# A change to a kernel

A Trainium2 kernel in raw Bass. Each change is traced through the code before it is run; then its result is given, and at the end why.

## The inputs

From the reference program:

~~~python
kernel_name = 'mk_prb_d1_jaxref_r8_b8db9f'
~~~

The reference program's inputs, by name, type and shape:

~~~text
L0_attn_x: float32 [4, 512, 256]
L0_attn_Wq: float32 [256, 256]
L0_attn_Wk: float32 [256, 16]
L0_attn_Wv: float32 [256, 16]
L0_attn_Wo: float32 [256, 256]
L0_attn_bo: float32 [256]
L0_ffn_router_w: float32 [256, 64]
L0_ffn_router_bias: float32 [64]
L0_ffn_wg: float32 [64, 256, 64]
L0_ffn_wu: float32 [64, 256, 64]
L0_ffn_wd: float32 [64, 64, 256]
L0_ffn_swg: float32 [2, 256, 256]
L0_ffn_swu: float32 [2, 256, 256]
L0_ffn_swd: float32 [2, 256, 256]
~~~

## The kernel

This version passes the check below. Parts that the changes do not touch are left out, as marked.

~~~python
import itertools
from contextlib import ExitStack
import numpy as np
import concourse.bass as bass
from concourse import mybir
B, L, D = 4, 512, 256
H, HD = 16, 16
ROT = HD // 4
WINDOW = 64
ROPE_BASE = 10000.0
MASKED = -1.0e9
E, F, TOPK = 64, 64, 4
S, HS = 2, 256
P = 128
NT = B * L // P
TPB = L // P
NC = D // P
QB = P // WINDOW
NBLK = NT * TOPK + E - 1
NQK = (H + 1) * HD
NPROJ = NQK + HD + E
# ... lines 22 to 26 left out
QROWS = 16
# ... lines 28 to 36 left out
def layout_constants():
# ... lines 38 to 63 left out
    for first in (True, False):
        e = np.zeros((2 * EDGE, NQG, P), np.float32)
        for u in range(NQG):
            lo = u % (WINDOW // QROWS) * QROWS
            e[:EDGE, u] = key[None, :] == lo + 1 + r[:, None]
            e[EDGE:, u] = key[None, :] == lo + 1 + WINDOW + r[:, None]
            none = (key <= lo) | (key >= lo + WINDOW + QROWS) | (first & (u < WINDOW // QROWS) & (key < WINDOW))
            e[:, u, none] = 0.0
            e[0, u, none] = e[EDGE, u, none] = 1.0
        edges.append(e.reshape(2 * EDGE, NQG * P))
    edge_rows = np.ascontiguousarray(np.concatenate([sees] + edges, 1))
    pack = lambda d: ({n: a.shape[1] for n, a in d.items()}, np.concatenate([np.asarray(a, np.float32) for a in d.values()], 1))
    w32, a32 = pack(f32)
    w16, a16 = pack(b16)
    to_b16 = lambda a: ((a.view(np.uint32) + 0x8000) >> 16).astype(np.uint16)
    return (w32, a32), (w16, to_b16(a16)), to_b16(edge_rows)
SEMAPHORES = (
    "x0 x1 x2 x3 edges c32 router wproj c16 bias scattered wsh wshd wo v1_0 v1_1 v1_2 v1_3 placed0 placed1 bo base_stored "
    "w0 w1 w2 w3 w4 w5 w6 w7 wdn acc0 acc1 acc2 acc3 xrow0 xrow1 xrow2 xrow3 xrow4 xrow5 xrow6 xrow7 y0 y1 y2 y3 y4 y5 out "
    "x_T logits proj q_T k_T by_query max_T by_key weighted o_T a_T shared projected g_T up down "
    "totals ranked expert_row attended "
    "root xT_out logit proj_qk expo q_part q_out exp aT th gT_out silu y_out "
    "stats moments var scaled rs normed biased route member totals_read rank_read slots rows "
    "q_left diag wslice shifted gate k_out k_near o_out max mpart max_out rden a_tok ah hs h y_out_dve expert_read with_x based sum "
    "v_fill fill prep roped k_split weights x_bo "
).split() + [f"fetched{T}" for T in range(NT - 1)] + [f"last_fetched{k}" for k in range(TOPK)]
# ... lines 90 to 105 left out
def build(nc, x, Wq, Wk, Wv, Wo, bo, router_w, router_bias, wg, wu, wd, swg, swu, swd, c32, c16, edges, w32, w16, out):
# ... lines 107 to 115 left out
    psum = ctx.enter_context(nc.psum_tensor("bank", [P, 8 * 512], f32))
    bank = [psum[:, i * 512:(i + 1) * 512] for i in range(8)]
# ... lines 118 to 120 left out
    wdn = sb("wdn", [P, E // 2 * D])
    xall = sb("xall", [P, NT * TOPK * D])
# ... lines 123 to 129 left out
    unread = sb("unread", [P, 1])
# ... lines 131 to 134 left out
    ident, identb = k32["ident"], k16["identb"]
# ... lines 136 to 146 left out
    diag, onesf = brow[:, 0:P], brow[:, P:2 * P]
    erow = sm.take(P)
    EG = 8
# ... lines 150 to 163 left out
    wproj = ar.take(NC * NPROJ).rearrange("p (c n) -> p c n", c=NC)
# ... lines 165 to 195 left out
    NX, NB, NY, NW = 8, 3, 6, 4
# ... lines 197 to 201 left out
    sg = [rg.take(P) for _ in range(NB)]
    yb = [rg.take(D) for _ in range(NY)]
    aTb = rg.take(NC * P).rearrange("p (c n) -> p c n", c=NC)
    ob = rg.take(D)
    XB = NT * TOPK
    x_half = [xall[:, c * P:] for c in range(NC)]
    wall_v = wall[:, :].rearrange("p (e n) -> p e n", n=WE)
    wdn_v = wdn[:, :].rearrange("p (j d) -> p j d", d=D)
    GN = GT * P
    af = Region(xall)
    wsh = af.take(NC * 2 * S * HS).rearrange("p (c g n f) -> p c g n f", c=NC, g=2, n=S)
    wshd = af.take(FC * D).rearrange("p (k d) -> p k d", k=FC)
    LATE_AT = af.o // D + E - 1
    acc = af.take(NT * D).rearrange("p (t d) -> p t d", t=NT)
    ACC_AT = af.o // D + E - 1
    hs = [af.take(FC * GN).rearrange("p (k n) -> p k n", k=FC) for _ in range(2)]
    th, ah = [af.take(GN) for _ in range(2)], [af.take(GN) for _ in range(2)]
    yk = wall[:, 0:NT * TOPK * D].rearrange("p (t k d) -> p t k d", t=NT, k=TOPK)
    out_t = out.rearrange("b (t p) d -> (b t) p d", p=P)
    small_bank = bank[6]
    small16 = small_bank[:, :].bitcast(bf16)
    rows = lambda w: w.rearrange("(p c) n -> p c n", c=NC)
    PER_T = QB * 2
    LOADS = {"wproj": 3 * 16, "wsh": 2 * S * 16, "wo": 4 * 16, "w": 2 * NC * 16, "wdn": E // EG * 16}
    XT = lambda T: (T + 1) * PER_T
    last_fill = 1 + 2 + 2
    def shared_units():
        for g in range(NT // GT + 1):
            for k in range(FC):
                if g < NT // GT:
# ... lines 232 to 241 stand in the diff
    late_tile = lambda T, i: LATE_TILES[T][i] if T < len(LATE_TILES) else ()
    proj_bank = lambda T: bank[(5, 7, 4, 6)[T] if T < TPB else (5, 7)[T % 2] if T < 2 * TPB else 7]
    BUSY = 22
    on_dve = lambda i: i < XB and i % 3 == 2
    N_Y_ACT = sum(not on_dve(i) for i in range(NBLK))
    def y_copied(i):
# ... lines 248 to 254 stand in the diff
        def wide_free():
            if wide_reader:
                sem, n = wide_reader[-1]
                pe.wait_ge(sem, n)
        def small_free():
            if small_reader:
                sem, n = small_reader[-1]
                pe.wait_ge(sem, n)
        def transpose_x(T):
# ... lines 264 to 269 left out
            pe.transpose(bank[T % 2][:, 0:P], x_n[b][:, t, 0::NC], ident)
            pe.transpose(bank[T % 2][:, P:2 * P], x_n[b][:, t, 1::NC], ident).then_inc(s["x_T"], 1)
# ... lines 272 to 284 left out
        def project(T):
            if T == 0:
                pe.wait_ge(s["wproj"], LOADS["wproj"])
# ... lines 288 to 295 left out
            ins.then_inc(s["proj"], 1)
        def stack(T, i):
# ... lines 298 to 300 left out
            if i == 0:
                pe.wait_ge(s["q_part"], 3 * T + 3)
            if T == 0 and i == 0:
                pe.wait_ge(s["proj_qk"], TPB)
            if T or i:
                pe.wait_ge(s["q_out"], 2 * T + i)
# ... lines 307 to 309 left out
            ins.then_inc(s["q_T"], 1)
        def stack_k(T):
            pe.wait_ge(s["k_split"], T // TPB + 1)
            small_free()
            pe.transpose(small16[0:SROWS + MROWS, 0:P], ktok[:, T, :], identb).then_inc(s["k_T"], 1)
            small_reader.append((s["k_out"], T + 1))
        def maxima(T, w):
            if w == 0:
                pe.wait_ge(s["k_near"], T + 1)
                pe.wait_ge(s["q_out"], 2 * T + 2)
            if T == 0 and w == 0:
                pe.wait_ge(s["edges"], 3 * 16)
            for e in range(2):
                n = PER_T * T + 2 * w + e
                if n >= 2:
                    pe.wait_ge(s["max"], n - 1)
                for i in range(4):
                    u, g = 4 * w + 2 * e + i // 2, i % 2
                    at = u % 4 * QROWS + 1
                    ins = pe.matmul(bank[e][:, i * NEAR:(i + 1) * NEAR],
                                    qS[0:KROWS, T % NQ, u, 8 * g:8 * g + 8, :].rearrange("p h q -> p (h q)"),
                                    kN[0:KROWS, near_of(T), u, at:at + NEAR], start=True, stop=True)
                ins.then_inc(s["by_query"], 1)
        def place(T):
            pe.wait_ge(s["mpart"], 2 * T + 2)
            small_free()
            pe.transpose(small16[0:MROWS * H, 0:P], negmax[T % 2].rearrange("p m n -> p (m n)"),
                         identb).then_inc(s["max_T"], 1)
            small_reader.append((s["max_out"], T + 1))
        def scores(T, w, e):
            n = PER_T * T + 2 * w + e
            if w == 0 and e == 0:
                pe.wait_ge(s[f"placed{T % 2}"], (T // 2 + 1) * MROWS * 16)
            if n == 0:
                pe.wait_ge(s["rank_read"], 2)
            if n >= 2:
                pe.wait_ge(s["exp"], n - 1)
            for i in range(2):
                u = 4 * w + 2 * e + i
                ins = pe.matmul(bank[2 + e][:, i * 256:(i + 1) * 256], kN[0:KROWS, near_of(T), u, :],
                                qS[0:KROWS, T % NQ, u, :, :].rearrange("p h q -> p (h q)"), start=True, stop=True)
            ins.then_inc(s["by_key"], 1)
        def weigh(T, w):
            n = QB * T + w
            pe.wait_ge(s["exp"], 2 * n + 2)
            if w == 1:
                v = v0[:, T, :]
            else:
                v = v1[:, T, :]
                if T % TPB == 0:
                    pe.wait_ge(s[f"v1_{T // TPB}"], 32)
                if T:
                    pe.wait_ge(s["o_out"], T)
                else:
                    pe.wait_ge(s["proj_qk"], 2 * TPB - 1)
            by_head = probs[n % 2].rearrange("p (u h q) -> p u h q", u=4, h=H)
            for j in range(4):
                ins = pe.matmul(bank[5][32 * j:32 * j + 32, w * 256:(w + 1) * 256], v,
                                by_head[:, :, 4 * j:4 * j + 4, :].rearrange("p u h q -> p u (h q)"), start=True, stop=True)
            ins.then_inc(s["weighted"], 1)
        def tokens(T):
            pe.wait_ge(s["o_out"], T + 1)
            small_free()
            for g in range(4):
                ins = pe.transpose(small_bank[:, g * P:(g + 1) * P], oT[:, g, :], ident)
            ins.then_inc(s["o_T"], 1)
            small_reader.append((s["a_tok"], T + 1))
        def attention(T):
            pe.wait_ge(s["a_tok"], T + 1)
            for c in range(NC):
                ins = pe.transpose(small_bank[:, c * P:(c + 1) * P], a_tok[:, c * P:(c + 1) * P], ident)
            ins.then_inc(s["a_T"], 1)
            small_reader.append((s["aT"], T + 1))
        def project_out(T):
            if T == 0:
                pe.wait_ge(s["wo"], LOADS["wo"])
            pe.wait_ge(s["aT"], T + 1)
            wide_free()
            for c in range(NC):
                ins = pe.matmul(bank[7][:, 0:D], aTb[:, c, :], wo_sb[:, c, :], start=c == 0, stop=c == NC - 1)
            ins.then_inc(s["attended"], 1)
            wide_reader.append((s["with_x"], T + 1))
        def totals():
            small_free()
            for i in range(2):
                pe.wait_ge(s["member"], i + 1)
                for t in range(8):
                    ins = pe.matmul(small_bank[:, i * E:(i + 1) * E], k16["ones"], member[:, 8 * i + t, :],
                                    start=t == 0, stop=t == 7)
            ins.then_inc(s["totals"], 1)
            small_reader.append((s["totals_read"], 1))
        def rank(i):
# ... lines 402 to 405 left out
            ranks = bank[2 + i][:, :].rearrange("p (t e) -> p t e", e=E)
            pe.matmul(ranks, k16["before"], here, start=True, stop=False, skip_group_check=True)
            for t in range(7):
                pe.matmul(ranks[:, t + 1:, :], k16["ones"], member[:, 8 * i + t, :].unsqueeze(1).to_broadcast([P, 7 - t, E]),
                          start=False, stop=False, skip_group_check=True)
# ... lines 411 to 419 stand in the diff
            for n, (kind, i) in enumerate(shared_units()):
                o = banks[n % len(banks)]
                if reader[n % len(banks)]:
                    sem, at = reader[n % len(banks)]
                    pe.wait_ge(sem, at)
                if kind == "hidden":
                    g, k = divmod(i, FC)
                    ex, f0 = divmod(k * P, HS)
                    if i == 0:
                        pe.wait_ge(s["wsh"], LOADS["wsh"])
                    for half in range(2):
                        for c in range(NC):
                            ins = pe.matmul(o[:, half * GN:(half + 1) * GN], wsh[:, c, half, ex, f0:f0 + P],
                                            xnT[:, c, g * GN:(g + 1) * GN], start=c == 0, stop=c == NC - 1)
                    ins.then_inc(s["shared"], 1)
                    reader[n % len(banks)] = (s["hs"], i + 1)
                else:
# ... lines 437 to 440 left out
                    for k in range(FC):
                        ins = pe.matmul(o[:, 0:D], hs[T // GT % 2][:, k, t * P:(t + 1) * P], wshd[:, k, :], start=k == 0,
# ... lines 443 to 445 left out
        def turn(b):
            pe.wait_ge(s[f"xrow{b % NX}"], (b // NX + 1) * 16)
            if b >= 2:
# ... lines 449 to 460 stand in the diff
                pe.wait_ge(s["wslice"], 1)
            if i % 4 == 0 and i < NBLK:
                pe.load(block_reg[i // 4 % 2], wslice[0:1, 2, i:i + 4])
# ... lines 464 to 470 stand in the diff
            o = pe.snap(block_reg[i // 4 % 2][i % 4], min_val=0, max_val=(XB - 1) * D)
            for c in range(NC):
                ins = pe.matmul(bank[1 + i % NB][:, 0:P], wcur[i % NW][:, c * 2 * F:(c + 1) * 2 * F],
                                x_half[c][:, bass.ds(o, P)], start=c == 0, stop=c == NC - 1)
            ins.then_inc(s["up"], 1)
        down_reg = [[ctx.enter_context(pe.register(f"down{n}_{i}")) for i in range(4)] for n in range(2)]
        def find_down(i):
            if i % 4 == 0 and i < NBLK:
                pe.load(down_reg[i // 4 % 2], wslice[0:1, 1, i:i + 4])
        def down(i):
            if i == 0:
                pe.wait_ge(s["attended"], NT)
                pe.wait_ge(s["o_out"], NT)
                pe.wait_ge(s["wdn"], LOADS["wdn"])
            pe.wait_ge(s["h"], i + 1)
            if i >= 2:
                sem, n = y_copied(i - 2)
                pe.wait_ge(sem, n)
            o = pe.snap(down_reg[i // 4 % 2][i % 4], min_val=0, max_val=(E // 2 - 1) * D)
            pe.matmul(y_bank(i), hT[i % NB], wdn[:, bass.ds(o, D)], start=True, stop=True).then_inc(s["down"], 1)
        busy()
        for T in range(NT):
# ... lines 493 to 499 left out
            if T == 13:
                stack_k(0)
            if T == 14:
# ... lines 503 to 512 stand in the diff
                stack(T + 1, 0)
            for t in late_tile(T, 1):
# ... lines 515 to 538 stand in the diff
            if T == EXPERT_ROW:
                expert_row()
            if T + 2 < NT:
# ... lines 542 to 567 stand in the diff
        act.dma_start(wproj[:, :, NQK + HD:], rows(router_w)).then_inc(s["router"], 16)
        def root(n):
            ts = slice(NORM[n][0] * TPB, (NORM[n][-1] + 1) * TPB)
            act.wait_ge(s["var"], n + 1)
            act.activation(newt[:, ts], var[:, ts], ACT.Sqrt).then_inc(s["root"], 1)
        def copy_xT(T):
            act.wait_ge(s["x_T"], T + 1)
            act.activation(xnT[:, :, T * P:(T + 1) * P], bank[T % 2][:, 0:D].rearrange("p (c n) -> p c n", c=NC),
                           ACT.Copy).then_inc(s["xT_out"], 1)
        def copy_qk(T):
            act.wait_ge(s["proj"], T + 1)
            act.activation(qkv[:, T, 0:NQK + HD], proj_bank(T)[:, 0:NQK + HD], ACT.Copy, scale=0.5).then_inc(s["proj_qk"], 1)
        def copy_logits(i):
            act.wait_ge(s["biased"], i + 1)
            act.activation(logit[:, 8 * i:8 * i + 8, :], bank[2 + i][:, :].rearrange("p (t e) -> p t e", e=E),
                           ACT.Copy).then_inc(s["logit"], 1)
        def cast(T, part):
            q, qt = qk[:, T, 0:H, :], qtok[T % 2]
            n, first = QPARTS.count(part), QPARTS.index(part)
            if part == 0:
                if T >= 2:
                    act.wait_ge(s["q_T"], 2 * (T - 2) + 2)
                act.wait_ge(s["roped"], T + 1)
            else:
                act.wait_ge(s["q_left"], 2 * T + part)
            source = q if part == 0 else rest[part - 1]
            act.activation(qt[:, :, first:first + n, :], source.unsqueeze(2).to_broadcast([P, H, n, HD]),
                           ACT.Copy).then_inc(s["q_part"], 1)
        def stack(T, i):
            act.wait_ge(s["q_T"], 2 * T + i + 1)
            if T >= NQ and i == 0:
                act.wait_ge(s["by_key"], XT(T - NQ))
            o = bank[4][:, :].bitcast(bf16).rearrange("p (h n) -> p h n", n=P)
            act.activation(qS[0:SROWS + MROWS, T % NQ, :, 8 * i:8 * i + 8, :].rearrange("p u h q -> p h u q"),
                           o[0:SROWS + MROWS].rearrange("p h (u q) -> p h u q", u=NQG), ACT.Copy).then_inc(s["q_out"], 1)
        def scores(T, w, e):
            n = QB * T + w
            if n >= 2 and e == 0:
                act.wait_ge(s["weighted"], n - 1)
            act.wait_ge(s["by_key"], 2 * n + e + 1)
            act.activation(probs[n % 2][:, e * 512:(e + 1) * 512], bank[2 + e][:, :], ACT.Exp).then_inc(s["exp"], 1)
        def attention(T):
            act.wait_ge(s["a_T"], T + 1)
            if T:
                act.wait_ge(s["attended"], T)
            act.activation(aTb, small_bank[:, 0:D].rearrange("p (c n) -> p c n", c=NC), ACT.Copy).then_inc(s["aT"], 1)
# ... lines 614 to 616 left out
        def shared():
            banks = [bank[i] for i in (0, 4, 7, 1, 2)]
            for n, (kind, i) in enumerate(shared_units()):
                if kind == "hidden":
                    act.wait_ge(s["shared"], i + 1)
                    if i >= 2:
# ... lines 623 to 642 stand in the diff
                act.wait_ge(s["h"], i - NB + 1)
            act.activation(sg[i % NB][0:F], bank[1 + i % NB][0:F, 0:P], ACT.Silu).then_inc(s["silu"], 1)
        def copy_y(i):
            if on_dve(i):
                return
            act.wait_ge(s["down"], i + 1)
            if i >= NY:
                act.wait_ge(s[f"y{i % NY}"], i // NY * 16)
            act.activation(yb[i % NY], y_bank(i), ACT.Copy).then_inc(s["y_out"], 1)
        act.wait_ge(s["v_fill"], 3)
        act.activation(unread[:, :], v1[:, 0, 0:1], ACT.Sqrt)
        root(0)
        for T in range(NT):
# ... lines 656 to 673 left out
                cast(1, 1)
            if T == 15:
                stack(0, 1)
# ... lines 677 to 684 stand in the diff
                cast(T + 2, 0)
            if T + 1 < NT:
                stack(T + 1, 0)
            for t in late_tile(T, 1):
                copy_qk(t)
            if T + 2 < NT:
# ... lines 691 to 701 stand in the diff
            for t in late_tile(T, 3):
                copy_qk(t)
            if T + 1 < NT:
# ... lines 705 to 726 stand in the diff
        shared()
    def vector(dve):
        rs_n = [0]
# ... lines 730 to 758 left out
        def stack(T):
            dve.wait_ge(s["k_T"], T + 1)
# ... lines 761 to 767 left out
        def near(T):
            there = [t for t in range(T) if near_of(t) == near_of(T)]
            if there:
                dve.wait_ge(s["by_key"], XT(there[-1]))
# ... lines 772 to 774 left out
            dve.tensor_copy(in_steps(to, (n * P, QB), (P + QROWS, n), (1, NEAR + 1)),
                            in_steps(of, (WINDOW, QB), (QROWS, n), (1, NEAR + 1))).then_inc(s["k_near"], 1)
        def leave(T, part):
            q, qt = qk[:, T, 0:H, :], qtok[T % 2]
            dve.wait_ge(s["q_part"], 3 * T + part + 1)
            if part:
                dve.wait_ge(s["q_left"], 2 * T + 1)
            dve.tensor_tensor(rest[part], q if part == 0 else rest[0], qt[:, :, QPARTS.index(part), :],
                              ALU.subtract).then_inc(s["q_left"], 1)
        def maxima(T, w):
            for e in range(2):
                dve.wait_ge(s["by_query"], PER_T * T + 2 * w + e + 1)
                dve.tensor_reduce(maxf[T % 2][:, w * 8 + 4 * e:w * 8 + 4 * e + 4],
                                  bank[e][:, 0:4 * NEAR].rearrange("p (g n) -> p g n", g=4), AX.X, ALU.max,
                                  negate=True).then_inc(s["max"], 1)
        def split(T):
            m, f = negmax[T % 2], maxf[T % 2]
            dve.wait_ge(s["max"], XT(T))
            if T >= 2:
                dve.wait_ge(s["max_T"], T - 1)
            dve.tensor_copy(m[:, 0, :], f).then_inc(s["mpart"], 1)
            dve.wait_ge(s["mpart"], 2 * T + 1)
            dve.tensor_tensor(m[:, 1, :], f, m[:, 0, :], ALU.subtract).then_inc(s["mpart"], 1)
        def place(T):
            dve.wait_ge(s["max_T"], T + 1)
            if T >= 2:
                dve.wait_ge(s[f"placed{T % 2}"], T // 2 * MROWS * 16)
            dve.tensor_copy(negmaxT[T % 2][0:MROWS * H, :], small16[0:MROWS * H, 0:P]).then_inc(s["max_out"], 1)
        def output(T):
            dve.wait_ge(s["weighted"], QB * T + 2)
            if T:
                dve.wait_ge(s["o_T"], T)
            dve.tensor_copy(oT.rearrange("p g (a q) -> p a g q", q=QROWS),
                            bank[5][:, :].rearrange("p (a g q) -> p a g q", g=4, q=QROWS)).then_inc(s["o_out"], 1)
        def tokens(T):
            o = small_bank[:, :].rearrange("p (j c) -> p j c", c=2 * HD)
            dve.wait_ge(s["o_T"], T + 1)
            if T:
                dve.wait_ge(s["a_T"], T)
            dve.reciprocal(rden.unsqueeze(2), o[:, :, HD:HD + 1]).then_inc(s["rden"], 1)
            dve.wait_ge(s["rden"], T + 1)
            dve.tensor_tensor(a_tok.rearrange("p (j c) -> p j c", c=HD), o[:, :, 0:HD],
                              rden.unsqueeze(2).to_broadcast([P, H, HD]), ALU.mult).then_inc(s["a_tok"], 1)
        def add_x(T):
            b, t = divmod(T, TPB)
            dve.wait_ge(s["attended"], T + 1)
            dve.wait_ge(s["x_bo"], b + 1)
# ... lines 822 to 827 stand in the diff
            ins.then_inc(s["route"], 1)
            dve.wait_ge(s["route"], route_n[0])
        over_k = lambda v: v.unsqueeze(2).to_broadcast([P, NT, TOPK])
        def routing():
# ... lines 832 to 834 left out
            chain(dve.memset(biased[:, :, E:], BEYOND))
            for i in range(2):
                ts = slice(8 * i, 8 * i + 8)
                dve.wait_ge(s["logits"], ts.stop)
                dve.tensor_tensor(biased[:, ts, 0:E], bank[2 + i][:, :].rearrange("p (t e) -> p t e", e=E),
                                  bias_sb[:, :].unsqueeze(1).to_broadcast([P, 8, E]), ALU.add).then_inc(s["biased"], 1)
                dve.wait_ge(s["biased"], i + 1)
                for t in range(8 * i, 8 * i + 8):
                    ins = dve.max(top8[:, t, :], biased[:, t, 0:E])
# ... lines 844 to 853 left out
            dve.tensor_copy(starts, small_bank[:, 0:2 * E].rearrange("p (i e) -> p i e", i=2)).then_inc(s["totals_read"], 1)
# ... lines 855 to 862 left out
            for i in range(2):
                ts = slice(8 * i, 8 * i + 8)
                dve.wait_ge(s["ranked"], i + 1)
                dve.tensor_tensor(lifted[:, ts, :], bank[2 + i][:, :].rearrange("p (t e) -> p t e", e=E),
                                  starts[:, i, :].unsqueeze(1).to_broadcast([P, 8, E]), ALU.add).then_inc(s["rank_read"], 1)
# ... lines 868 to 878 left out
            dve.memset(onesf, 1.0).then_inc(s["diag"], 1)
# ... lines 880 to 920 left out
            chain(dve.tensor_reduce(emax, gate[:, :, :], AX.X, ALU.add))
            chain(dve.reciprocal(emax, emax))
            dve.tensor_tensor(gate[:, :, :], gate[:, :, :], over_k(emax), ALU.mult).then_inc(s["gate"], 1)
# ... lines 924 to 930 stand in the diff
            chain(dve.tensor_scalar(halfmask[:, :], diag, k32["half"], None, ALU.is_equal))
            chain(dve.scalar_tensor_tensor(onesf, diag, -float(E // 2), erow, ALU.mult, ALU.add))
            yield
            chain(dve.tensor_scalar(wslice[0:1, 1, :], onesf[0:1, :], float(D), None, ALU.mult))
            chain(dve.scalar_tensor_tensor(diag[0:1, :], erow[0:1, :], -1.0, k16["ramp"][0:1, :], ALU.mult, ALU.add))
            chain(dve.tensor_scalar(diag[0:1, :], diag[0:1, :], float(NT * TOPK - 1), None, ALU.min))
            dve.tensor_scalar(wslice[0:1, 2, :], diag[0:1, :], float(D), None, ALU.mult).then_inc(s["wslice"], 1)
        def hidden(i):
            u = bank[1 + i % NB][F:P, 0:P]
            dve.wait_ge(s["silu"], i + 1)
            if i >= NB:
                dve.wait_ge(s["down"], i - NB + 1)
            for half in (slice(0, F), slice(F, P)):
                ins = dve.scalar_tensor_tensor(hT[i % NB][half], u, halfmask[half, i:i + 1], sg[i % NB][0:F],
                                               ALU.mult, ALU.mult)
            ins.then_inc(s["h"], 1)
        def copy_y(i):
            if not on_dve(i):
                return
            dve.wait_ge(s["down"], i + 1)
            if i >= NY:
                dve.wait_ge(s[f"y{i % NY}"], i // NY * 16)
            dve.tensor_copy(yb[i % NY], y_bank(i)).then_inc(s["y_out_dve"], 1)
        def shared():
            banks = [bank[i] for i in (0, 4, 7, 1, 2)]
            for n, (kind, i) in enumerate(shared_units()):
# ... lines 957 to 968 left out
                else:
# ... lines 970 to 973 left out
                    dve.tensor_tensor(acc[:, T, :], acc[:, T, :], o[:, 0:D], ALU.add).then_inc(s["based"], 1)
# ... lines 975 to 1005 left out
        route = routing()
        next(route)
        leave(1, 0)
        next(route)
        stack(0)
# ... lines 1011 to 1053 stand in the diff
        pool.memset(v0[:, :, HD:], 0.5).then_inc(s["v_fill"], 1)
        pool.memset(v1[:, :, :], 0.5).then_inc(s["v_fill"], 1)
        pool.wait_ge(s["v_fill"], 2)
        pool.memset(v1[0:WINDOW, :, 0:HD], 0.0).then_inc(s["v_fill"], 1)
# ... lines 1058 to 1115 left out
        def pick_weights(i):
# ... lines 1117 to 1119 left out
            if i < E and i % EG == 0:
                pool.wait_ge(s[f"w{i // EG}"], LOADS["w"])
            if i >= NW:
                pool.wait_ge(s["up"], i - NW + 1)
# ... lines 1124 to 1128 left out
        for T in range(TPB):
# ... lines 1130 to 1134 left out
        for b in range(B):
            pool.wait_ge(s["normed"], (b + 1) * TPB)
            pool.tensor_tensor(x_in[b], x_in[b], bo_sb.unsqueeze(1).to_broadcast([P, TPB, D]), ALU.add).then_inc(s["x_bo"], 1)
        slots = scatter()
        for T in range(NT):
# ... lines 1140 to 1145 left out
            else:
                for i in range(SCATTERED_AT(T)):
                    if i < 2:
                        pool.wait_ge(s["by_query"], PER_T * T + 2 * i + 2)
                    elif i == 2:
                        pool.wait_ge(s["by_key"], PER_T * (T - 1) + 3)
                    else:
                        pool.wait_ge(s["weighted"], QB * (T - 1) + i - 2)
                    next(slots, None)
                    next(pieces, None)
        for _ in slots:
# ... lines 1157 to 1159 left out
        pool.wait_ge(s["weights"], NBLK)
        for i in range(NBLK - NY, NBLK):
            pool.wait_ge(s[f"y{i % NY}"], (i // NY + 1) * 16)
        pool.wait_ge(s["up"], NBLK)
        pool.wait_ge(s["rows"], 1)
        for T in range(NT):
# ... lines 1166 to 1169 left out
    def sync(sp):
        def load_x(b):
            sp.dma_start(x_in[b], x_b[b]).then_inc(s[f"x{b}"], 16)
        def load_experts(groups):
            for i in groups:
                es = slice(i * EG, (i + 1) * EG)
                for g, w in enumerate((wg, wu)):
                    src = w[es].rearrange("e (p c) f -> p c e f", c=NC)
                    for c in range(NC):
                        n = (2 * c + g) * F
                        sp.dma_start(wall_v[:, es, n:n + F], src[:, c]).then_inc(s[f"w{i}"], 16)
# ... lines 1181 to 1184 left out
        for w, n in ((Wq, H * HD), (Wk, HD), (Wv, HD)):
            sp.dma_start(wproj[:, :, col:col + n], rows(w)).then_inc(s["wproj"], 16)
# ... lines 1187 to 1189 left out
        sp.dma_start(cb[:, :].bitcast(mybir.dt.uint16), c16).then_inc(s["c16"], 16)
        sp.dma_start(bias_sb[:, :], router_bias.partition_broadcast(P)).then_inc(s["bias"], 16)
        sp.dma_start(bo_sb, bo.partition_broadcast(P)).then_inc(s["bo"], 16)
# ... lines 1193 to 1196 left out
        sp.dma_start(b16_bits(qS[edge].rearrange("p a u h q -> p a (u h q)")), every(sees, NQ)).then_inc(s["edges"], 16)
        sp.dma_start(b16_bits(kN[edge, 0].rearrange("p u n -> p (u n)")), first).then_inc(s["edges"], 16)
        sp.dma_start(b16_bits(kN[edge, 1:].rearrange("p a u n -> p a (u n)")), every(others, 2)).then_inc(s["edges"], 16)
        sp.wait_ge(s["x3"], 16)
        heads = Wo.rearrange("(j g e) d -> g j e d", g=4, e=HD)
        for g in range(4):
            r = g % 2 * 4 * HD
            sp.dma_start(wo_sb[r:r + 4 * HD, g // 2, :], heads[g]).then_inc(s["wo"], 16)
        for _ in load_experts(range(2)):
            pass
        sp.wait_ge(s["v_fill"], 3)
        def load_v1(b):
            ts = slice(b * TPB, (b + 1) * TPB)
            sp.wait_ge(s["proj_qk"], (b + 1) * TPB)
            sp.dma_start(v1[WINDOW:P, ts, 0:HD], v0[0:WINDOW, ts, 0:HD]).then_inc(s[f"v1_{b}"], 16)
            sp.dma_start(v1[0:WINDOW, b * TPB + 1:(b + 1) * TPB, 0:HD],
                         v0[WINDOW:P, b * TPB:(b + 1) * TPB - 1, 0:HD]).then_inc(s[f"v1_{b}"], 16)
        def load_down():
            for j in range(0, E // 2, EG):
                for h in range(2):
                    e = h * E // 2 + j
                    sp.dma_start(wdn_v[h * F:(h + 1) * F, j:j + EG], wd[e:e + EG].rearrange("j f d -> f j d")).then_inc(s["wdn"], 16)
                    yield
        def place(T):
            sp.wait_ge(s["max_out"], T + 1)
            if T >= NQ:
                sp.wait_ge(s["by_key"], XT(T - NQ))
            for i in range(MROWS):
                dst = qS[SROWS + i:SROWS + i + 1, T % NQ, :, :, :].rearrange("o u (g h) q -> o (u g) (h q)", g=2)
                sp.dma_start(dst, negmaxT[T % 2][i * H:(i + 1) * H, :]).then_inc(s[f"placed{T % 2}"], 16)
        def store_base(T):
            sp.wait_ge(s["with_x"], T + 1)
            sp.dma_start(base_d[T], ob).then_inc(s["base_stored"], 16)
        def load_block(b):
            if b == 0:
                sp.wait_ge(s["scattered"], NT * TOPK * 16)
                sp.wait_ge(s["gate"], 1)
            if b == NX // 2:
                sp.wait_ge(s["wslice"], 1)
# ... lines 1236 to 1266 stand in the diff
            sp.dma_start(y_d[i * P:(i + 1) * P, :], yb[i % NY]).then_inc(s[f"y{i % NY}"], 16)
        def load_late():
            sp.wait_ge(s["up"], LATE_AT)
            for g, w in enumerate((swg, swu)):
                for n in range(S):
                    sp.dma_start(wsh[:, :, g, n, :], rows(w[n])).then_inc(s["wsh"], 16)
                    yield
            sp.dma_start(wshd, swd.rearrange("s (k p) d -> p (s k) d", p=P)).then_inc(s["wshd"], 16)
            yield
        def load_base():
            sp.wait_ge(s["up"], ACC_AT)
            for b in range(B):
                ts = slice(b * TPB, (b + 1) * TPB)
                sp.dma_start(acc[:, ts, :], base_d[ts].rearrange("t p d -> p t d")).then_inc(s[f"acc{b}"], 16)
                yield
# ... lines 1282 to 1291 stand in the diff
                next(late, None)
            if i > ACC_AT + 2 and i % 4 == 0:
                next(base, None)
        for i in range(NBLK - 4, NBLK):
            store_y(i)
        for _ in late:
            pass
        for T in range(NT):
            sp.wait_ge(s["sum"], TOPK * (T + 1))
            sp.dma_start(out_t[T], acc[:, T, :]).then_inc(s["out"], 16)
        sp.wait_ge(s["out"], NT * 16)
# ... lines 1303 to 1308 left out
_INS = ["x", "Wq", "Wk", "Wv", "Wo", "bo", "router_w", "router_bias", "wg", "wu", "wd", "swg", "swu", "swd"]
# ... lines 1310 to 1322 left out
~~~

## The check

Each version is built for the chip and then run in the instruction-level simulator with its race detector on. The run must end, and the outputs must be finite and agree with the reference within bounds. A version can fail by a data race, a semaphore race, a deadlock, NaN or inf, wrong values, a read of memory that it has not written, or a refusal by the build. The simulator fills memory that was never written with NaN and refuses most reads of bytes that still belong to an earlier tile.

## Change 1, to the kernel above

~~~diff
--- before.py
+++ after.py
@@ -232,10 +232,10 @@
                     yield "hidden", g * FC + k
                 if g and k % 2:
                     yield "project", (g - 1) * GT + k // 2
-    FIRST = 8
+    FIRST, OF_DVE, EARLY = 28, 12, 3
     ROUTE = ((1, 1, 1), (1, 0, 1))
-    route_at = lambda T: ROUTE[T] if T < len(ROUTE) else (0, 0, 2 - T % 2)
-    EXPERT_ROW, EXPONENTS = 12, 4
+    route_at = lambda T: ROUTE[T] if T < len(ROUTE) else (0, 0, 2 - T % 2 if T < 12 else 1)
+    EXPERT_ROW, EXPONENTS = 13, 4
     SCATTERED_AT = lambda T: 5 if T <= 11 else 4
     NORM = ((0,), (1,), (2, 3))
     LATE_TILES = (((4,), (5,), (6,), (7,)), ((8,), (), (9,), ())) + tuple(((), (), (t,), ()) for t in range(10, NT))
@@ -248,7 +248,7 @@
         done = sum(on_dve(j) == on_dve(i) for j in range(i + 1))
         return (s["y_out_dve"] if on_dve(i) else s["y_out"]), done
     y_bank = lambda i: bank[5 + i % 2][:, 0:D]
-    turn_bank = lambda b: bank[b % 2 if b < FIRST else 7 * (b % 2)]
+    turn_bank = lambda b: bank[4 * (b % 2)]
     def tensor(pe):
         small_reader = [(s["proj_qk"], TPB)]
         wide_reader = []
@@ -411,9 +411,9 @@
             pe.matmul(ranks, k16["lift"], here, start=False, stop=True, skip_group_check=True).then_inc(s["ranked"], 1)
         def expert_row():
             pe.wait_ge(s["diag"], 1)
-            small_free()
-            pe.matmul(small_bank[:, 0:P], onesf, diag, start=True, stop=True).then_inc(s["expert_row"], 1)
-            small_reader.append((s["expert_read"], 1))
+            wide_free()
+            pe.matmul(bank[7][:, 0:P], onesf, diag, start=True, stop=True).then_inc(s["expert_row"], 1)
+            wide_reader.append((s["expert_read"], 1))
         def shared():
             banks = [bank[i] for i in (0, 4, 7, 1, 2)]
             reader = [None] * len(banks)
@@ -449,12 +449,15 @@
                 pe.wait_ge(s["gT_out"], b - 1)
             elif b == 0:
                 pe.wait_ge(s["max"], XT(NT - 1))
-            if b == FIRST:
-                pe.wait_ge(s["with_x"], NT)
+            else:
+                pe.wait_ge(s["q_out"], 2 * NT)
             o = turn_bank(b)
             for c in range(NC):
                 ins = pe.transpose(o[:, c * P:(c + 1) * P], xrow[b % NX][:, c::NC], ident)
             ins.then_inc(s["g_T"], 1)
+        def turns(lo, hi):
+            for b in range(lo, hi):
+                turn(b)
         block_reg = [[ctx.enter_context(pe.register(f"block{n}_{i}")) for i in range(4)] for n in range(2)]
         def find_block(i):
             if i == 0:
@@ -464,7 +467,7 @@
         def up(i):
             if i == 0:
                 pe.wait_ge(s["exp"], XT(NT - 1))
-            pe.wait_ge(s["gT_out"], max(FIRST, min(i, XB - 1) + 1))
+            pe.wait_ge(s["gT_out"], min(i, XB - 1) + 1)
             if i >= NB:
                 pe.wait_ge(s["h"], i - NB + 1)
             pe.wait_ge(s["weights"], i + 1)
@@ -503,10 +506,8 @@
                 stack(0, 1)
         logits(NT - 1)
         stack_k(1)
-        for T in range(NT + 2):
-            last = 0 < T <= NT
-            if T < NT:
-                maxima(T, 0)
+        for T in range(NT):
+            maxima(T, 0)
             for t in late_tile(T, 0):
                 project(t)
             if T + 1 < NT:
@@ -515,24 +516,22 @@
                 project(t)
             if T > 1:
                 tokens(T - 2)
-            if T < NT:
-                maxima(T, 1)
+            maxima(T, 1)
             for t in late_tile(T, 2):
                 project(t)
             if T == 0:
                 totals()
                 for i in range(2):
                     rank(i)
-            if last:
+            if T:
                 scores(T - 1, 0, 0)
                 scores(T - 1, 0, 1)
             if T > 1:
                 attention(T - 2)
-            if last:
+            if T:
                 scores(T - 1, 1, 0)
-            if T < NT:
-                place(T)
-            if last:
+            place(T)
+            if T:
                 scores(T - 1, 1, 1)
             for t in late_tile(T, 3):
                 project(t)
@@ -542,26 +541,45 @@
                 stack_k(T + 2)
             if T + 1 < NT:
                 stack(T + 1, 1)
-            if last:
+            if T:
                 weigh(T - 1, 0)
                 weigh(T - 1, 1)
             if T > 1:
                 project_out(T - 2)
-            if T >= NT:
-                for b in range(4 * (T - NT), 4 * (T - NT) + 4):
-                    turn(b)
+        turns(0, 4)
+        tokens(NT - 2)
+        turns(4, 8)
+        attention(NT - 2)
+        scores(NT - 1, 0, 0)
+        scores(NT - 1, 0, 1)
+        turns(8, 10)
+        scores(NT - 1, 1, 0)
+        scores(NT - 1, 1, 1)
+        turns(10, 12)
+        weigh(NT - 1, 0)
+        weigh(NT - 1, 1)
+        project_out(NT - 2)
+        turns(12, 16)
+        tokens(NT - 1)
         find_block(0)
-        for i in range(NBLK + 4):
+        for i in range(EARLY):
+            up(i)
+        turns(16, 20)
+        attention(NT - 1)
+        turns(20, 24)
+        project_out(NT - 1)
+        turns(24, FIRST)
+        find_down(0)
+        find_block(EARLY + 1)
+        for i in range(EARLY + 1, NBLK + 4):
             if FIRST <= i < XB:
                 turn(i)
-            if i >= 4:
-                down(i - 4)
-            if i >= 3:
-                find_down(i - 3)
-            if 1 <= i <= NBLK:
+            down(i - 4)
+            find_down(i - 3)
+            if i <= NBLK:
                 up(i - 1)
             find_block(i + 1)
-        pe.wait_ge(s["q_out"], 2 * NT)
+        pe.wait_ge(s["with_x"], NT)
         shared()
     def scalar(act):
         act.dma_start(cf[:, :], c32).then_inc(s["c32"], 16)
@@ -623,20 +641,22 @@
                         act.wait_ge(s["ah"], i - 1)
                     act.activation(th[i % 2], banks[n % len(banks)][:, 0:GN], ACT.Tanh, scale=0.5).then_inc(s["th"], 1)
         def turn(b):
-            if b == 0:
+            if b == OF_DVE:
+                act.wait_ge(s["gT_out"], OF_DVE)
                 act.wait_ge(s["q_left"], 2 * NT)
-                act.wait_ge(s["q_part"], 3 * NT)
                 act.wait_ge(s["k_T"], NT)
-                act.wait_ge(s["weighted"], QB * FIRST)
-            elif b == FIRST:
+                act.wait_ge(s["q_T"], 2 * NT)
+                act.wait_ge(s["proj"], NT)
                 act.wait_ge(s["weighted"], QB * NT)
             elif b == SCORES_AT:
                 act.wait_ge(s["by_key"], XT(NT - 1))
-                act.wait_ge(s["weighted"], QB * NT)
                 act.wait_ge(s["a_T"], NT)
                 act.wait_ge(s["attended"], NT)
             act.wait_ge(s["g_T"], b + 1)
             act.activation(xall[:, b * D:(b + 1) * D], turn_bank(b)[:, 0:D], ACT.Copy).then_inc(s["gT_out"], 1)
+        def turns(lo, hi):
+            for b in range(lo, hi):
+                turn(b)
         def silu(i):
             act.wait_ge(s["up"], i + 1)
             if i >= NB:
@@ -677,8 +697,7 @@
         copy_logits(0)
         cast(1, 2)
         copy_logits(1)
-        for T in range(NT + 2):
-            last = 0 < T <= NT
+        for T in range(NT):
             for t in late_tile(T, 0):
                 copy_qk(t)
             if T + 2 < NT:
@@ -691,11 +710,11 @@
                 cast(T + 2, 1)
             for t in late_tile(T, 2):
                 copy_qk(t)
-            if last:
+            if T:
                 scores(T - 1, 0, 0)
             if T > 1:
                 attention(T - 2)
-            if last:
+            if T:
                 scores(T - 1, 0, 1)
                 scores(T - 1, 1, 0)
                 scores(T - 1, 1, 1)
@@ -705,22 +724,27 @@
                 stack(T + 1, 1)
             if T + 2 < NT:
                 cast(T + 2, 2)
-            if T >= NT:
-                for b in range(4 * (T - NT), 4 * (T - NT) + 4):
-                    turn(b)
             if T == 0:
                 act.wait_ge(s["c32"], 16)
                 act.activation(unread[:, :], ident[:, 0:1], ACT.Exp)
             if T == EXPONENTS:
                 exponents()
-            if T == NT:
-                act.activation(unread[:, :], ident[:, 0:1], ACT.Silu)
-        for i in range(NBLK + 4):
+        attention(NT - 2)
+        for w in range(QB):
+            for e in range(2):
+                scores(NT - 1, w, e)
+        act.activation(unread[:, :], ident[:, 0:1], ACT.Silu)
+        turns(OF_DVE, 16)
+        for i in range(EARLY):
+            silu(i)
+        turns(16, 20)
+        attention(NT - 1)
+        turns(20, FIRST)
+        for i in range(EARLY + 1, NBLK + 4):
             if FIRST <= i < XB:
                 turn(i)
-            if i >= 4:
-                copy_y(i - 4)
-            if 1 <= i <= NBLK:
+            copy_y(i - 4)
+            if i <= NBLK:
                 silu(i - 1)
             if i == NBLK:
                 act.activation(unread[:, :], ident[:, 0:1], ACT.Tanh)
@@ -822,6 +846,17 @@
             if T:
                 dve.wait_ge(s["base_stored"], T * 16)
             dve.tensor_tensor(ob, bank[7][:, 0:D], x_in[b][:, t, :], ALU.add).then_inc(s["with_x"], 1)
+        def turn(b):
+            if b == 0:
+                dve.wait_ge(s["q_part"], 3 * NT)
+                dve.wait_ge(s["q_left"], 2 * NT)
+                dve.wait_ge(s["k_T"], NT)
+                dve.wait_ge(s["weighted"], QB * (NT - 2))
+            dve.wait_ge(s["g_T"], b + 1)
+            dve.tensor_copy(xall[:, b * D:(b + 1) * D], turn_bank(b)[:, 0:D]).then_inc(s["gT_out"], 1)
+        def turns(lo, hi):
+            for b in range(lo, hi):
+                turn(b)
         route_n = [0]
         def chain(ins):
             route_n[0] += 1
@@ -924,7 +959,7 @@
             yield
             dve.wait_ge(s["expert_row"], 1)
             dve.wait_ge(s["diag"], 1)
-            dve.tensor_copy(erow, small_bank[:, 0:P]).then_inc(s["expert_read"], 1)
+            dve.tensor_copy(erow, bank[7][:, 0:P]).then_inc(s["expert_read"], 1)
             dve.wait_ge(s["expert_read"], 1)
             chain(dve.tensor_scalar(wslice[0:1, 0, :], erow[0:1, :], float(WE), None, ALU.mult))
             chain(dve.tensor_scalar(diag, erow, float(E // 2), None, ALU.is_ge))
@@ -1011,43 +1046,44 @@
         near(0)
         next(route)
         leave(1, 1)
-        for T in range(NT + 2):
+        for T in range(NT):
             steps = route_at(T)
-            last = 0 < T <= NT
             if T + 1 < NT:
                 stack(T + 1)
-            if T < NT:
-                maxima(T, 0)
+            maxima(T, 0)
             if T + 2 < NT:
                 leave(T + 2, 0)
             if T > 1:
                 tokens(T - 2)
             for _ in range(steps[0]):
                 next(route, None)
-            if T < NT:
-                maxima(T, 1)
-                split(T)
+            maxima(T, 1)
+            split(T)
             for _ in range(steps[1]):
                 next(route, None)
             if T + 2 < NT:
                 leave(T + 2, 1)
-            if T < NT:
-                place(T)
+            place(T)
             for _ in range(steps[2]):
                 next(route, None)
             if T + 1 < NT:
                 near(T + 1)
-            if last:
+            if T:
                 output(T - 1)
             if T > 1:
                 add_x(T - 2)
-        for _ in route:
-            pass
-        for i in range(NBLK):
-            if i >= 4:
-                copy_y(i - 4)
-            if i >= 1:
-                hidden(i - 1)
+        turns(0, 4)
+        tokens(NT - 2)
+        turns(4, OF_DVE)
+        output(NT - 1)
+        add_x(NT - 2)
+        tokens(NT - 1)
+        for i in range(EARLY):
+            hidden(i)
+        add_x(NT - 1)
+        for i in range(EARLY + 1, NBLK):
+            copy_y(i - 4)
+            hidden(i - 1)
         hidden(NBLK - 1)
         shared()
     def gpsimd(pool):
@@ -1236,31 +1272,34 @@
             if b >= NX:
                 sp.wait_ge(s["g_T"], b - NX + 1)
             sp.dma_start(xrow[b % NX], xs_d[b * P:(b + 1) * P, :]).then_inc(s[f"xrow{b % NX}"], 16)
+        def load_blocks(lo, hi):
+            for b in range(lo, hi):
+                load_block(b)
         sp.wait_ge(s["normed"], NT)
         load_v1(0)
         loads = load_experts(range(2, EG - 2))
         last_but_one = load_experts((EG - 2,))
         DOWN_AT = 13
-        for T in range(NT + 2):
-            if T < NT:
-                place(T)
+        for T in range(NT):
+            if T == NT - 1:
+                load_blocks(0, NX)
+            place(T)
             if T % TPB == 2 and T + 2 < NT:
                 load_v1(T // TPB + 1)
             if T == 2 * TPB + 2:
                 loads = itertools.chain(loads, last_but_one)
             if T == DOWN_AT:
                 sp.wait_ge(s["gate"], 1)
-                loads = itertools.chain(loads, load_down())
-            if T == NT:
-                sp.wait_ge(s["by_key"], XT(NT - 1))
-            if T <= NT:
-                next(loads, None)
+                loads = load_down()
+            for _ in range(2 if T < DOWN_AT else 3 if T < NT - 1 else 0):
                 next(loads, None)
             if T > 1:
                 store_base(T - 2)
-            if T == NT - 1:
-                for b in range(NX):
-                    load_block(b)
+        load_blocks(NX, 20)
+        store_base(NT - 2)
+        load_blocks(20, 32)
+        store_base(NT - 1)
+        load_blocks(32, FIRST + NX)
         def store_y(i):
             sem, n = y_copied(i)
             sp.wait_ge(sem, n)
@@ -1282,10 +1321,12 @@
         late, base = load_late(), load_base()
         last_group = load_experts((EG - 1,))
         for i in range(NBLK):
-            if i + NX < XB:
+            if FIRST <= i < XB - NX:
                 load_block(i + NX)
             if i % 4 == 0:
                 next(last_group, None)
+            if i in (2, 6):
+                next(loads, None)
             if i >= 4:
                 store_y(i - 4)
             if i > LATE_AT + 2 and i % 2:
~~~

### Trace

1. Hunks, in order.
- Constants: FIRST 8→28, OF_DVE=12, EARLY=3, `route_at` slower from T=12, EXPERT_ROW 12→13.
- `turn_bank`: banks 0 and 4, where it was 0/1 and then 0/7.
- `expert_row`: bank 6 → bank 7, `wide_reader`.
- PE `turn`: b==1 waits `q_out` 32. `up`: `gT_out` wait lowered to i+1.
- PE loop: shortened to NT, with a hand-written tail. Blocks 0..27 are turned there, and up 0..2 run early.
- ACT: turns from b=12 on, tail rewritten.
- DVE: new `turn` for b<12 (`gT_out`); the `expert_read` source moves; the draining loop over `route` is removed.
- SP: `load_blocks`, earlier xrow loads, a new pacing of `loads`, and `if i in (2, 6): next(loads, None)`.

2. Bank 0/4 turns. Bank 0 was read by DVE maxima; turn(0) waits `max` XT(15)=64. Bank 4 was read by ACT `stack`; turn(1) waits `q_out` 32. From b=2, `gT_out` ≥ b-1 means that the copy of b-2, the same bank, has completed. This holds for b=2 (1), b=14 (13) and b=27 (26).

3. Two engines increment `gT_out`. Can a count be met by the wrong increment? DVE gives 1..12, and ACT begins with `act.wait_ge(s["gT_out"], OF_DVE)` at b=12. ACT's first increment follows all of DVE's, so each value has one meaning.

4. `up(i)` with `gT_out` ≥ i+1. The slot is ramp minus `erow`, clipped to 63, so for a non-negative `erow` it is at most i. Banks 1, 2, 3: up(0) waits exp 64, and `max` 64 was waited at turn(0).

5. `route` no longer drains. The printed nexts are 3 before the loop, 3+2 for T=0,1, 15 for T=2..11 and 4 for T=12..15, which gives 27. The yields lie mostly in omitted lines. In the old code, PE's stack_k(14) waited `expert_read` right after `expert_row` at T=12, so the reading piece had to be next 24 or 25. Piece 25 falls at T=13 now, matching EXPERT_ROW=13, and the wslice piece falls at T=14. Piece 24 would not match. The printed lines do not decide between them.

6. Bank 7 at T=13: `expert_row` follows project_out(10), and `wide_free` waits with_x 11, which add_x(10) gives at T=12. project_out(11) then waits `expert_read`. With the piece at T=13, DVE reaches it before add_x(11), so there is no cycle.

7. Tail around SP. At T=15, load_blocks(0,8) waits scattered, gate and wslice, none of which needs place(15) in the printed lines. Then come place(15), store_base(13), and blocks 8..19, needing `g_T` up to 12. PE reaches turn 11 after scores(15), fed by place(15). DVE add_x(14) waits base_stored 14*16, given by store_base(13). Blocks 20..31 need `g_T` 24 and PE turn 23 needs xrow7 from block 23, which SP loads at `g_T` 16. store_base(15) needs with_x 16, after project_out(15), which follows turn 23. These waits resolve.

8. SCORES_AT is not printed. ACT waits `attended` 16 there, and PE issues project_out(15) after turn(23), which needs `gT_out` 22. A value of 22 or more is safe; the value itself cannot be read. Likewise, whether blocks 8..11 overlie something still read by weigh(15) depends on omitted layout lines.

9. Loads before DOWN_AT. Two nexts for T=0..12 give 26. If each DMA yields, groups 2..5 take 16, finished at T=7, and group 6 takes 4, at T=10,11. The `loads = load_down()` replacement then drops nothing. The yield line of `load_experts` is left out.

10. `load_down` itself is fully printed. `for j in range(0, E // 2, EG)` gives j=0,8,16,24, with two halves each: 8 DMAs, one yield after each. `LOADS["wdn"]` is E//EG*16 = 128, so all 8 are needed. The old code issued two at each of T=13,14,15,16, all 8 before the block loop. Now `3 if T < NT - 1 else 0` gives 3 at T=13, 3 at T=14 and 0 at T=15: 6 DMAs, or 96. The rest must come from `if i in (2, 6)` in SP's final loop.

11. Does the eighth DMA arrive before something on SP needs it? SP by hand:
- i=0: a last_group next.
- i=2: the seventh DMA, `wdn` can reach 112.
- i=4: a last_group next, then `store_y(0)`.
- i=5: store_y(1).
- i=6: the eighth DMA.

store_y(0) runs `sem, n = y_copied(i)` and `sp.wait_ge(sem, n)`. on_dve(0) is false (0%3 = 0), so it waits `y_out` ≥ 1. SP's stream is sequential and stops there until ACT copies y 0.

12. ACT copy_y(0) begins with `act.wait_ge(s["down"], i + 1)`, so `down` ≥ 1. PE down(0) has `pe.wait_ge(s["wdn"], LOADS["wdn"])`, that is 128. With seven DMAs complete, `wdn` stands at 112. The missing 16 come only from the `next(loads, None)` at SP i=6, which lies behind store_y(0). So PE waits for wdn, SP for y_out, and ACT for down. Nothing else printed increments `wdn`, and the old count of 8 DMAs already accounts for the whole constant.

13. Could down(0) be passed otherwise? The wait sits under `if i == 0`, and the PE loop calls down(0) at i=4, the first trip. No other down precedes it. Could SP skip store_y(0)? `if i >= 4: store_y(i - 4)` is unconditional. The cycle closes on every schedule.

14. Remaining places. `find_block(4)` and `find_down(0)` moved before the loop reproduce old trips 0..3. SP's tail loads blocks to 35 (FIRST+NX-1), and the final loop continues with i=28 → 36 up to i=55 → 63, so no block is lost.

15. Weighing. Overlaps in the omitted layout might show a race, but no printed line proves one. The cycle in steps 10 to 12 is certain: the eighth `wdn` transfer is queued behind a store that needs its result. The forecast is a hang at the first down matmul.

Verdict before the run: it deadlocks (chance of passing: 3 in 100).

### Result

The version deadlocked.

~~~text
DeadlockException: Deadlock detected!
simulate(): machine quiescent with 6 timeline(s) still parked — deadlock:
  Core 0: PE waits for SP, SP waits for ACT, ACT waits for PE.
  Core 0: PE is stuck at I-2379 (EventSemaphore, just before kernel.py:493): s_wdn (Sem130) is 112 and must be >= 128. SP I-283 (DMACopy, kernel.py:1254) would add 16, but comes 2 instructions after I-280, where SP is stuck.
  Core 0: SP is stuck at I-280 (DMACopy, kernel.py:1306): s_y_out (Sem182) is 0 and must be >= 1. ACT I-6607 (Activation, kernel.py:671) would add 1, but ACT is stuck at it; 105 more instructions would add to it.
  Core 0: ACT is stuck at I-6607 (Activation, kernel.py:671): s_down (Sem165) is 0 and must be >= 1. PE I-2386 (Matmult, kernel.py:493) would add 1, but comes 2 instructions after I-2379, where PE is stuck; 126 more instructions would add to it.
  Core 0: DVE is stuck at I-8450 (EventSemaphore, just before kernel.py:979): s_silu (Sem181) is 3 and must be >= 4. ACT I-6610 (Activation, kernel.py:664) would add 1, but comes 2 instructions after I-6607, where ACT is stuck; 123 more instructions would add to it.
  Core 0: PL is stuck at I-11483 (FusedRegOps, just before kernel.py:1163): s_up (Sem164) is 3 and must be >= 4. PE I-2403 (Matmult, kernel.py:476) would add 1, but comes 7 instructions after I-2379, where PE is stuck; 123 more instructions would add to it.
~~~

## Trying a fix

Steps 10 to 12 already found this fault. PE's wait for `s_wdn` 128 against 112 is `down(0)`, SP's for `s_y_out` is `store_y(0)`, and ACT's for `s_down` is `copy_y(0)`. `if i in (2, 6)` puts the eighth transfer after that store. It must be issued before i=4.

~~~diff
--- before.py
+++ after.py
@@ -1326,5 +1326,5 @@
             if i % 4 == 0:
                 next(last_group, None)
-            if i in (2, 6):
+            if i in (2, 3):
                 next(loads, None)
             if i >= 4:
~~~

Both remaining `load_down` transfers are now issued before `store_y(0)` at i=4, so `wdn` can reach 128 without any copied y. `load_block(35)` has already waited `g_T` 28, which PE gives after its last scores and weigh, so the earlier write should meet no attention reader. Six transfers at T=13 and T=14 plus two make eight. The remaining risk is a race or wrong value in the block loop or overlaid buffers that the hang hid. Chance of passing: 80 in 100.

The patched version passed the check.

The run confirms that sending the eighth transfer at trip 3 ends the hang, and no race or wrong value shows; the patched version was not run on a chip. The patch cures the fault and gives up only the later place of one DMA. "It must be issued before i=4" is too strong: in trip 4, `next(loads, None)` stands before `if i >= 4:`, so `(2, 4)` would also come before `store_y(0)`.

## Why change 1 failed

The rule comes from the code: a DMA placed behind a wait on its own queue never issues if that wait needs the DMA's own result. Before the change the pacing sent all of `load_down` ahead of the block loop, so no store of a copied y stood in front of any part of it.

A chip would hang too (not run): these are ordinary semaphore waits, and the Trainium skill lists an unsatisfiable set of waits as a cause of hangs.

The trace in hindsight. Steps 10 to 12 decided it, and they hold. The message has PE stuck in `down(0)`, which its stream reaches only after `turn(27)` and `project_out(15)`, and SP stuck in `store_y(0)`, after `store_base(15)`, so the waits followed in steps 6 and 7 did resolve. That also settles step 5's matching of `expert_row` and step 8's SCORES_AT as far as a hang goes. Step 5's piece number, step 8's layout and step 9's yields rested on left-out lines; the patched version leaves these parts unchanged and passes, so they cause no failure under this check. Step 1 passes over the removed SP wait on `by_key`. The patched version passes without it: before the last two transfers of `load_down`, SP has already waited `g_T` 28 in `load_block(35)`, and PE gives that count after its last scores.

To carry over. When a change spreads a generator's DMAs into a later loop, count how many have issued before each wait on the same queue. Where that wait needs a result of the DMAs' consumer, compare the number with the full count that the consumer needs to make this result.
